# A change to a kernel

A Trainium2 kernel in Tile. Each change is traced through the code before it is run; then its result is given, and at the end why.

## The inputs

From the reference program:

~~~python
kernel_name = 'mk_decoder_preln_d1_seqx_r4_23ee3c'
~~~

The reference program's inputs, by name, type and shape:

~~~text
x: float32 [4, 512, 512]
ctx_512: float32 [4, 512, 128]
L0_attn_weight_qkv: float32 [3072, 512]
L0_attn_weight_proj: float32 [512, 2048]
L0_ffn_gate_w: float32 [8, 512]
L0_ffn_w1: float32 [8, 352, 512]
L0_ffn_w2: float32 [8, 352, 512]
L0_ffn_w3: float32 [8, 512, 352]
L0_ffn_sw1: float32 [704, 512]
L0_ffn_sw2: float32 [704, 512]
L0_ffn_sw3: float32 [512, 704]
~~~

## The kernel

This version passes the check below. Parts that the changes do not touch are left out, as marked.

~~~python
from contextlib import ExitStack
import concourse.bass as bass
import concourse.tile as tile
from concourse import mybir
from concourse.masks import make_causal_mask, make_identity
from concourse._compat import with_exitstack
F32 = mybir.dt.float32
BF16 = mybir.dt.bfloat16
AF = mybir.ActivationFunctionType
ALU = mybir.AluOpType
AX = mybir.AxisListType
PSUM = bass.MemoryType.PSUM
P = 128
B, S, HID = 4, 512, 512
NT = S // P
NC = HID // P
NKV, QPG, D = 4, 4, 128
XKV, XG, XD = 8, 4, 16
E, I = 8, 352
IS = 2 * I
NI = -(-IS // P)
TT = B * NT
NTILE = (2 * B * S + E * (P - 1)) // P
I32 = mybir.dt.int32
IC = [(0, 128), (128, 128), (256, 96)]
EPS = 1e-5
MASK = -3.0e38
@with_exitstack
def decoder_kernel(
# ... lines 30 to 32 left out
    cx: bass.AP,
    wqkvT: bass.AP,
    wprojT: bass.AP,
    gateT: bass.AP,
# ... lines 37 to 41 left out
    sw3T: bass.AP,
    out: bass.AP,
):
    nc = tc.nc
    const = ctx.enter_context(tc.tile_pool(name="const", bufs=1))
    xpool = ctx.enter_context(tc.tile_pool(name="xpool", bufs=1))
    small = ctx.enter_context(tc.tile_pool(name="small", bufs=4))
    ident = const.tile([P, P], F32, tag="ident", name="ident")
    make_identity(nc, ident)
    ident16 = const.tile([P, P], BF16, tag="ident16", name="ident16")
    nc.vector.tensor_copy(ident16, ident)
# ... lines 53 to 57 left out
    nc.gpsimd.memset(ones16, 1.0)
    tri16 = const.tile([P, P], BF16, tag="tri16", name="tri16")
    nc.gpsimd.affine_select(
        out=tri16,
        in_=ones16,
        compare_op=ALU.is_gt,
        fill=0.0,
        base=0,
        pattern=[[1, P]],
        channel_multiplier=-1,
    )
    column = const.tile([P, P], F32, tag="column", name="column")
    nc.gpsimd.iota(
        column,
        pattern=[[1, P]],
        base=0,
        channel_multiplier=0,
        allow_small_or_imprecise_dtypes=True,
    )
    back = const.tile([P, TT], F32, tag="back", name="back")
    nc.gpsimd.iota(
        back,
        pattern=[[1, TT]],
        base=-TT,
        channel_multiplier=0,
        allow_small_or_imprecise_dtypes=True,
    )
    rownum = const.tile([P, 1], F32, tag="rownum", name="rownum")
    nc.gpsimd.iota(
        rownum,
        pattern=[[0, 1]],
        base=0,
        channel_multiplier=1,
        allow_small_or_imprecise_dtypes=True,
    )
    mults = const.tile([P, E, TT], F32, tag="mults", name="mults")
    nc.gpsimd.iota(
        mults,
        pattern=[[0, E], [P, TT]],
        base=0,
        channel_multiplier=0,
        allow_small_or_imprecise_dtypes=True,
    )
    tileno = const.tile([P, NTILE, E], F32, tag="tileno", name="tileno")
    nc.gpsimd.iota(
        tileno,
        pattern=[[1, NTILE], [0, E]],
        base=0,
        channel_multiplier=0,
        allow_small_or_imprecise_dtypes=True,
    )
    mhalf = const.tile([P, NT], F32, tag="mhalf", name="mhalf")
    nc.gpsimd.memset(mhalf, -0.5)
    before = const.tile([P, E, E], F32, tag="before", name="before")
    nc.gpsimd.memset(before, 1.0)
    nc.gpsimd.affine_select(
        out=before,
        in_=before,
        compare_op=ALU.is_gt,
        fill=0.0,
        base=0,
        pattern=[[1, E], [-1, E]],
# ... lines 120 to 143 stand in the diff
            nc.tensor.transpose(t[:, c, :], src[:, c * P : (c + 1) * P], ident)
        copy(dst[:, :, s * P : (s + 1) * P], t)
    QSCALE = float(1.0 / D**0.5)
    OFF = [0, 128, 384, 768]
    late_pj = ctx.enter_context(ExitStack())
    pj = late_pj.enter_context(tc.tile_pool(name="proj", bufs=1, side="right"))
    with ExitStack() as ph:
        wp = ph.enter_context(tc.tile_pool(name="wattn", bufs=1))
        p2 = ph.enter_context(tc.tile_pool(name="a2", bufs=2))
        ps = ph.enter_context(tc.tile_pool(name="aps", bufs=2, space=PSUM))
        nc.sync.dma_start(xb[0], x[0].rearrange("(s p) d -> p s d", p=P))
        wqkv_v = wqkvT.rearrange("(c p) (g w) -> p c g w", p=P, g=NKV)
        wv = wp.tile([P, NC, NKV, D], F32, tag="wv", name="wv")
        for c in range(NC):
            nc.sync.dma_start(wv[:, c], wqkv_v[:, c, :, (QPG + 1) * D :])
        wqk, wpr = [], []
        for g in range(NKV):
            t = wp.tile([P, NC, (QPG + 1) * D], F32, tag=f"wqk{g}", name=f"wqk{g}")
            nc.sync.dma_start(t, wqkv_v[:, :, g, : (QPG + 1) * D])
            wqk.append(t)
            t = pj.tile([P, QPG, HID], F32, tag=f"wpr{g}", name=f"wpr{g}")
            nc.sync.dma_start(
                t,
                wprojT[g * QPG * D : (g + 1) * QPG * D].rearrange(
                    "(h p) d -> p h d", p=P
                ),
            )
            wpr.append(t)
            if g + 1 < B:
                nc.sync.dma_start(
                    xb[g + 1], x[g + 1].rearrange("(s p) d -> p s d", p=P)
                )
        def norm_and_v(b):
            xnT = p2.tile([P, NC, S], F32, tag="xnT", name=f"xnT{b}", bufs=1)
            xn = [
                p2.tile([P, HID], F32, tag="xn", name=f"xn{b}_{s}", bufs=4)
                for s in range(NT)
            ]
            layernorm(b, lambda s: xn[s])
            for s in range(NT):
                transpose_in(ps, xn[s], xnT, s, nc.scalar.copy)
            v = []
            for s in range(NT):
                pv = ps.tile([P, HID], F32, tag="mm", name=f"pv{b}_{s}")
                for c in range(NC):
                    nc.tensor.matmul(
                        pv,
                        lhsT=xnT[:, c, s * P : (s + 1) * P],
                        rhs=wv[:, c].rearrange("p g d -> p (g d)"),
                        start=c == 0,
                        stop=c == NC - 1,
                    )
                vt = p2.tile([P, NKV, D], F32, tag="v", name=f"v{b}_{s}", bufs=5)
                nc.scalar.copy(vt.rearrange("p g d -> p (g d)"), pv)
                v.append(vt)
            return xnT, v
        def project(b, g, h, xnT):
            pq = ps.tile([P, S], F32, tag="mm", name=f"pq{b}_{g}_{h}")
            for c in range(NC):
                nc.tensor.matmul(
                    pq,
                    lhsT=wqk[g][:, c, h * D : (h + 1) * D],
                    rhs=xnT[:, c, :],
                    start=c == 0,
                    stop=c == NC - 1,
                )
            if h == QPG:
                t = p2.tile([P, S], F32, tag="kT", name=f"kT{b}_{g}")
                nc.scalar.copy(t, pq)
            else:
                t = p2.tile([P, S], F32, tag="qT", name=f"qT{b}_{g}_{h}", bufs=3)
                nc.scalar.mul(t, pq, QSCALE)
            return t
        def softmax_rows(b, g, h, qT, kT):
            pr = p2.tile([P, 10 * P], F32, tag="pr", name=f"pr{b}_{g}_{h}")
            nmx = small.tile([P, NT], F32, tag="nmx", name=f"nmx{b}_{g}_{h}")
            sm = small.tile([P, NT], F32, tag="sm", name=f"sm{b}_{g}_{h}")
            for i in range(NT):
                n = (i + 1) * P
                sc = ps.tile([P, S], F32, tag="sc", name=f"sc{b}_{g}_{h}_{i}")
# ... lines 224 to 233 left out
                nc.vector.tensor_reduce(
                    nmx[:, i : i + 1], sc[:, :n], AX.X, ALU.max, negate=True
                )
                nc.scalar.activation(
                    pr[:, OFF[i] : OFF[i] + n],
                    sc[:, :n],
                    AF.Exp,
# ... lines 241 to 243 left out
            rs = small.tile([P, NT], F32, tag="rs", name=f"rs{b}_{g}_{h}")
            nc.vector.reciprocal(rs, sm)
            for i in range(NT):
                q = pr[:, OFF[i] : OFF[i] + (i + 1) * P]
                nc.vector.tensor_scalar(q, q, rs[:, i : i + 1], None, ALU.mult)
            return pr
        def attend(b, g, h, pr, v):
            prT = p2.tile([P, NT, S], F32, tag="prT", name=f"prT{b}_{g}_{h}", bufs=1)
            for i in range(NT):
                t = ps.tile([P, NC, P], F32, tag="t", name=f"tp{b}_{g}_{h}_{i}")
                for j in range(i + 1):
                    nc.tensor.transpose(
                        t[:, j, :], pr[:, OFF[i] + j * P : OFF[i] + (j + 1) * P], ident
                    )
                copy = nc.scalar.copy if i == 1 else nc.vector.tensor_copy
                copy(prT[:, : i + 1, i * P : (i + 1) * P], t[:, : i + 1, :])
            po = ps.tile([P, S], F32, tag="po", name=f"po{b}_{g}_{h}")
            for j in range(NT):
                nc.tensor.matmul(
                    po[:, j * P :],
                    lhsT=v[j][:, g, :],
                    rhs=prT[:, j, j * P :],
                    start=j == 0,
                    stop=j == NT - 1,
                )
            o = pj.tile([P, S], F32, tag="oT", name=f"oT{b}_{g}_{h}", bufs=NKV * QPG)
            nc.scalar.copy(o, po)
            return o
        def add_projection(b, g, outs):
            for s in range(NT):
                pj = ps.tile([P, HID], F32, tag="mm", name=f"pj{b}_{g}_{s}")
                for h in range(QPG):
                    nc.tensor.matmul(
                        pj,
                        lhsT=outs[h][:, s * P : (s + 1) * P],
                        rhs=wpr[g][:, h, :],
                        start=h == 0,
                        stop=h == QPG - 1,
                    )
                nc.vector.tensor_tensor(xb[b][:, s, :], pj, xb[b][:, s, :], ALU.add)
        late = None
        last_outs = []
        def finish(b, g, h, pr, v, outs):
            outs.append(attend(b, g, h, pr, v))
            if h == QPG - 1:
                if b == B - 1:
                    last_outs.append(outs)
                else:
                    add_projection(b, g, outs)
        for b in range(B):
            xnT, v = norm_and_v(b)
            for g in range(NKV):
                kT = project(b, g, QPG, xnT)
                outs = []
                for h in range(QPG):
                    qT = project(b, g, h, xnT)
                    pr = softmax_rows(b, g, h, qT, kT)
                    if late is not None:
                        finish(*late)
                    late = (b, g, h, pr, v, outs)
        finish(*late)
    fpool = ctx.enter_context(tc.tile_pool(name="ffn", bufs=1))
    dram = ctx.enter_context(tc.tile_pool(name="dram", bufs=1, space=bass.MemoryType.DRAM))
    normed = dram.tile([B * S + 1, HID], F32, tag="normed", name="normed")
    probs = fpool.tile([P, TT, E], F32, tag="probs", name="probs")
# ... lines 309 to 322 stand in the diff
        nonlocal sh, sw12, swl, sw3, hT
        sh = late_sh.enter_context(tc.tile_pool(name="shared", bufs=1, side="right"))
        sw12 = sh.tile([P, NC, 2, IS - HALF], F32, tag="sw12", name="sw12")
        swl = sh.tile([P, NC, 2, HALF], F32, tag="swl", name="swl")
# ... lines 327 to 338 stand in the diff
    def group(jobs, bank, name, operands, done):
        held = []
        for k, (lhsT, rhs) in enumerate(operands):
# ... lines 342 to 348 stand in the diff
                    done(held[0])
            jobs.append(job)
# ... lines 351 to 359 stand in the diff
        fn = fnTs[b]
        for j in range(NI - 1):
# ... lines 362 to 371 stand in the diff
                    bank,
                    f"sh{b}_{j}_{k}",
                    [
                        (sw12[:, c, k, j * P : (j + 1) * P], fn[:, c, :])
                        for c in range(NC)
                    ],
                    done,
# ... lines 379 to 389 stand in the diff
            jobs,
            bank,
            f"sh{b}_l",
            [(swl[:, c].rearrange("p k i -> p (k i)"), fn[:, c, :]) for c in range(NC)],
            both,
        )
        for s in range(NT):
            cols = slice(s * P, (s + 1) * P)
            group(
                jobs,
                bank,
                f"sy{b}_{s}",
                [(hT[j][:, cols], sw3[:, j, :]) for j in range(NI - 1)]
                + [(hT[NI - 1][HALF:, cols], sw3[HALF:, NI - 1, :])],
                add_to(b, s, True),
            )
        return jobs
    with ExitStack() as ph:
        p1 = ph.enter_context(tc.tile_pool(name="c1", bufs=1))
        p2 = ph.enter_context(tc.tile_pool(name="c2", bufs=2))
        ps = ph.enter_context(tc.tile_pool(name="cps", bufs=1, space=PSUM))
        NB = 4
        NU = B * XKV
        qTs = [p1.tile([P, S], F32, tag=f"qT{n}", name=f"cqT{n}") for n in range(NB)]
        kTs = [p1.tile([P, S], F32, tag=f"kT{n}", name=f"ckT{n}") for n in range(NB)]
        vpad = [
            p1.tile([P, NT, XKV, 32], F32, tag=f"vpad{n}", name=f"vpad{n}") for n in range(2)
# ... lines 417 to 439 stand in the diff
            return t[:, n * P : (n + 1) * P]
# ... lines 441 to 478 stand in the diff
            s, gp = divmod(step, 2)
            if step == 0:
                nmxs[n] = p2.tile([P, NT, XG], F32, tag="nmx", name=f"cnmx{n}")
            scs = [single(f"s1_{n}_{step}_{i}") for i in range(2)]
# ... lines 483 to 489 stand in the diff
                        start=True,
                        stop=True,
                    )
                )
# ... lines 494 to 513 stand in the diff
            q, k = qTs[n % NB], kTs[n % NB]
            t, gp = divmod(step, 2)
            scs = [
                ps.tile([P, S], F32, tag="s2", name=f"s2_{n}_{step}_{i}", bufs=3)
                for i in range(2)
            ]
            ws = [
                p2.tile([P, S], F32, tag="w", name=f"w{n}_{step}_{i}", bufs=10)
                for i in range(2)
            ]
# ... lines 524 to 530 stand in the diff
                        start=True,
                        stop=True,
                    )
# ... lines 534 to 545 stand in the diff
                    start=t == 0,
                    stop=t == NT - 1,
# ... lines 548 to 596 stand in the diff
                        start=c == 0,
# ... lines 598 to 636 stand in the diff
                bank,
                f"pl{s}",
                [
                    (last_outs[g][h][:, s * P : (s + 1) * P], wpr[g][:, h, :])
                    for g in range(NKV)
                    for h in range(QPG)
                ],
                add_to(B - 1, s),
            )
        def run(some, count):
            for job in some[:count]:
# ... lines 648 to 663 stand in the diff
                run(fill, len(fill))
                late_pj.close()
                open_shared()
            mm1, mm2, after = [], [], []
            if 0 <= m < NU:
                ws, exps = weights(m, mstep, mm2)
                after.append(exps)
            if n < NU:
                after.append(row_maxima(n, step, mm1))
            for j in range(2):
                for mm in (mm2, mm1):
                    if mm:
# ... lines 676 to 691 stand in the diff
                last = None
            if 0 < n <= NU and step == 0:
# ... lines 694 to 704 stand in the diff
                if mstep % 2 == 0:
                    held = ws
                else:
                    po = nextpo
# ... lines 709 to 728 stand in the diff
    w1all = wall.tile([P, E, NC, I], F32, tag="w1all", name="w1all")
    w2all = wall.tile([P, E, NC, I], F32, tag="w2all", name="w2all")
    slots, gains = [], []
    with ExitStack() as ph:
        ps = ph.enter_context(tc.tile_pool(name="dps", bufs=1, space=PSUM))
        pd = ph.enter_context(ExitStack())
        p2 = pd.enter_context(tc.tile_pool(name="d2", bufs=1))
        sel = p2.tile([P, TT, E], BF16, tag="sel", name="sel")
        nc.vector.tensor_scalar(sel, ranks, 1.5, None, ALU.is_lt)
        pos = ps.tile([P, TT, E], F32, tag="pos", name="pos")
        nc.tensor.matmul(pos, lhsT=tri16, rhs=sel, start=True, stop=False)
        for d in range(1, TT):
            nc.tensor.matmul(
                pos[:, d:, :],
                lhsT=ones16,
                rhs=sel[:, : TT - d, :],
                start=False,
                stop=d == TT - 1,
            )
        tot = ps.tile([P, E], F32, tag="tot", name="tot")
        for d in range(TT):
            nc.tensor.matmul(
                tot, lhsT=ones16, rhs=sel[:, d, :], start=d == 0, stop=d == TT - 1
            )
        full = p2.tile([P, E, TT], F32, tag="full", name="full")
        nc.vector.tensor_tensor(
            full, tot.unsqueeze(2).to_broadcast([P, E, TT]), mults, ALU.is_gt
        )
        ntile = p2.tile([P, E], F32, tag="ntile", name="ntile")
        nc.vector.tensor_reduce(ntile, full, AX.X, ALU.add)
        ahead = p2.tile([P, E, E], F32, tag="ahead", name="ahead")
        nc.vector.tensor_tensor(
            ahead, before, ntile.unsqueeze(1).to_broadcast([P, E, E]), ALU.mult
        )
        first = p2.tile([P, E], F32, tag="first", name="first")
        nc.vector.tensor_reduce(first, ahead, AX.X, ALU.add)
        end = p2.tile([P, E], F32, tag="end", name="end")
        nc.vector.tensor_tensor(end, first, ntile, ALU.add)
        past = p2.tile([P, NTILE, E], F32, tag="past", name="past")
        nc.vector.tensor_tensor(
            past, tileno, end.unsqueeze(1).to_broadcast([P, NTILE, E]), ALU.is_ge
        )
        whose = p2.tile([P, NTILE], F32, tag="whose", name="whose")
        nc.vector.tensor_reduce(whose, past, AX.X, ALU.add)
        owner = fpool.tile([P, NTILE], I32, tag="owner", name="owner")
        nc.vector.tensor_scalar(owner, whose, float(E - 1), None, ALU.min)
        nc.vector.tensor_scalar(first, first, float(P), None, ALU.mult)
        slot = p2.tile([P, TT, E], F32, tag="slot", name="slot")
        nc.vector.tensor_tensor(
            slot, pos, first.unsqueeze(1).to_broadcast([P, TT, E]), ALU.add
        )
        for k in range(2):
            mine = p2.tile([P, TT, E], F32, tag="mine", name=f"mine{k}")
            nc.vector.scalar_tensor_tensor(
                mine, ranks, float(k), slot, ALU.is_equal, ALU.mult
            )
            at = p2.tile([P, TT], F32, tag="at", name=f"at{k}")
            nc.vector.tensor_reduce(at, mine, AX.X, ALU.add)
            t = fpool.tile([P, TT], I32, tag=f"slots{k}", name=f"slots{k}")
            nc.vector.tensor_copy(t, at)
            slots.append(t)
            nc.vector.scalar_tensor_tensor(
                mine, ranks, float(k), probs, ALU.is_equal, ALU.mult
            )
            t = fpool.tile([P, TT], F32, tag=f"gains{k}", name=f"gains{k}")
            nc.vector.tensor_reduce(t, mine, AX.X, ALU.add)
# ... lines 795 to 799 left out
        parts = []
        for op, value in ((ALU.bitwise_and, P - 1), (ALU.arith_shift_right, 7)):
# ... lines 802 to 805 left out
            parts.append(f)
        place, tile_ = parts
        pick = ps.tile([P, 5, NTILE], F32, tag="pick", name="pick")
        tiles = tileno[:, :, 0]
        for k in range(2):
            half = slice(k * TT, (k + 1) * TT)
# ... lines 812 to 814 left out
            nc.vector.tensor_tensor(
                in_tile,
                tiles.unsqueeze(1).to_broadcast([P, TT, NTILE]),
                tile_[:, half].unsqueeze(2).to_broadcast([P, TT, NTILE]),
                ALU.is_equal,
            )
            nc.vector.tensor_tensor(
                at_place,
                column.unsqueeze(1).to_broadcast([P, TT, P]),
                place[:, half].unsqueeze(2).to_broadcast([P, TT, P]),
                ALU.is_equal,
            )
            nc.vector.tensor_scalar(nums[:, :, 0], in_tile, rownum, None, ALU.mult)
            nc.vector.tensor_tensor(
                nums[:, :, 1],
                in_tile,
                back.unsqueeze(2).to_broadcast([P, TT, NTILE]),
                ALU.mult,
            )
            rest = gains[k]
            for i in range(3):
                g = p2.tile([P, TT], BF16, tag=f"g{i}", name=f"g{k}_{i}")
                nc.vector.tensor_copy(g, rest)
                nc.vector.tensor_tensor(
                    nums[:, :, 2 + i],
                    in_tile,
                    g.unsqueeze(2).to_broadcast([P, TT, NTILE]),
                    ALU.mult,
                )
                if i < 2:
                    left = p2.tile([P, TT], F32, tag=f"left{i}", name=f"left{k}_{i}")
                    nc.vector.tensor_tensor(left, rest, g, ALU.subtract)
# ... lines 847 to 856 left out
        nc.vector.tensor_scalar(own, pick[:, 0], float(B * S), None, ALU.add)
        picked = fpool.tile([P, NTILE], I32, tag="picked", name="picked")
        nc.vector.scalar_tensor_tensor(picked, pick[:, 1], float(P), own, ALU.mult, ALU.add)
        gain = fpool.tile([P, NTILE], F32, tag="gain", name="gain")
        nc.vector.tensor_copy(gain, pick[:, 2])
        nc.vector.tensor_tensor(gain, pick[:, 3], gain, ALU.add)
        nc.vector.tensor_tensor(gain, pick[:, 4], gain, ALU.add)
        pd.close()
        rx = ctx.enter_context(tc.tile_pool(name="rx", bufs=2))
        for e in range(E):
            nc.sync.dma_start(w1all[:, e], w1T[e].rearrange("(c p) i -> p c i", p=P))
            nc.sync.dma_start(w2all[:, e], w2T[e].rearrange("(c p) i -> p c i", p=P))
        for job in shared_jobs(
            B - 1, lambda name: ps.tile([P, S], F32, tag="fill", name=name, bufs=4)
        ):
            job()
    late_sh.close()
    rows = out.rearrange("b s d -> (b s) d")
    with ExitStack() as ph:
        wl = ph.enter_context(tc.tile_pool(name="wall3", bufs=1, side="right"))
        p2 = ph.enter_context(tc.tile_pool(name="r2", bufs=2))
        ps = ph.enter_context(tc.tile_pool(name="rps", bufs=2, space=PSUM))
        w3all = wl.tile([P, E, len(IC), HID], F32, tag="w3all", name="w3all")
        for e in range(E):
# ... lines 881 to 884 left out
        def enter(t):
            xg = rx.tile([P, HID], F32, tag="xg", name=f"xg{t}", bufs=4)
            nc.gpsimd.indirect_dma_start(
                out=xg,
                out_offset=None,
                in_=normed,
                in_offset=bass.IndirectOffsetOnAxis(ap=picked[:, t : t + 1], axis=0),
            )
            xT = rx.tile([P, NC, P], F32, tag="xT", name=f"xT{t}")
            transpose_in(ps, xg, xT, 0, nc.scalar.copy)
            loads, (e,) = nc.values_load_multi_w_load_instructions(
                owner[0:1, t : t + 1],
                engines=[mybir.EngineType.PE],
                min_val=0,
                max_val=E - 1,
                skip_runtime_bounds_check_because="a count of at most E - 1 by its minimum",
                bass_reorder=False,
            )
            for i in loads:
                tc.keep_in_program_order(i)
            h1 = ps.tile([P, I], F32, tag="h1", name=f"h1_{t}")
            h2 = ps.tile([P, I], F32, tag="h2", name=f"h2_{t}")
            for h, w in ((h1, w1all), (h2, w2all)):
                for c in range(NC):
                    nc.tensor.matmul(
                        h,
                        lhsT=xT[:, c, :],
                        rhs=w[:, e, c, :],
                        start=c == 0,
                        stop=c == NC - 1,
                    )
            sl = p2.tile([P, I], F32, tag="sl", name=f"sl{t}")
            nc.scalar.activation(sl, h1, AF.Silu)
            hm = p2.tile([P, I], F32, tag="hm", name=f"hm{t}", bufs=BEHIND + 2)
            nc.vector.tensor_tensor(hm, h2, sl, ALU.mult)
            return t, e, hm
        def leave(t, e, hm):
            ht = ps.tile([P, len(IC), P], F32, tag="ht", name=f"ht{t}", bufs=1)
            for ic, (i0, m) in enumerate(IC):
                nc.tensor.transpose(ht[:m, ic, :], hm[:, i0 : i0 + m], ident)
            hT = p2.tile([P, len(IC), P], F32, tag="hT", name=f"hT{t}")
            nc.vector.tensor_copy(hT[:, 0:2, :], ht[:, 0:2, :])
            nc.vector.tensor_copy(hT[: I - 256, 2, :], ht[: I - 256, 2, :])
            y = ps.tile([P, HID], F32, tag="y", name=f"y{t}", bufs=1)
            for ic, (_, m) in enumerate(IC):
                nc.tensor.matmul(
                    y,
                    lhsT=hT[:m, ic, :],
# ... lines 933 to 937 left out
            nc.scalar.activation(yo, y, AF.Copy, scale=gain[:, t : t + 1])
            nc.gpsimd.indirect_dma_start(
# ... lines 940 to 943 left out
                bounds_check=B * S - 1,
                oob_is_err=False,
                compute_op=ALU.add,
# ... lines 947 to 949 left out
        for t in range(NTILE):
            late.append(enter(t))
# ... lines 952 to 967 left out
):
# ... lines 969 to 971 left out
    laid = {
        "x": x,
        "cx": ctx_512,
        "wqkvT": np.swapaxes(L0_attn_weight_qkv, 0, 1),
        "wprojT": np.swapaxes(L0_attn_weight_proj, 0, 1),
        "gateT": np.swapaxes(L0_ffn_gate_w, 0, 1),
# ... lines 978 to 982 left out
        "sw3T": np.swapaxes(L0_ffn_sw3, 0, 1),
    }
    nc = bacc.Bacc("TRN2", target_bir_lowering=False, num_devices=1)
    arrays, args = {}, []
    for name, a in laid.items():
        a = np.ascontiguousarray(a)
        arrays[f"in_{name}"] = a
        args.append(
            nc.dram_tensor(
# ... lines 992 to 994 left out
    args.append(nc.dram_tensor("out_0", (B, S, HID), F32, kind="ExternalOutput").ap())
    with tile.TileContext(nc) as tc:
        decoder_kernel(tc, *args)
    r = run_bass_kernel_spmd(nc, [arrays], core_ids=[0])
    return r.results[0]["out_0"]
~~~

## The check

Each version is built for the chip and then run in the instruction-level simulator with its race detector on. The run must end, and the outputs must be finite and agree with the reference within bounds. A version can fail by a data race, a semaphore race, a deadlock, NaN or inf, wrong values, a read of memory that it has not written, or a refusal by the build. The simulator fills memory that was never written with NaN and refuses most reads of bytes that still belong to an earlier tile. Tile gives a tile its slot at its first write; tiles of one tag take their slots in the order in which the code first writes them, while other ready work may be reordered; a deadlock over slots is found when the kernel is built. The race detector takes semaphore waits and drains, with what follows from them, as order. Queue order serves between TensorE's matmuls and transposes, except in the row-tile case below; on another engine it does not order a compute instruction's write after an earlier compute instruction's read, whatever the distance. It also counts as data races, when nothing orders them, two engines on one PSUM bank and 32-partition quadrant, reads included; two matmuls from different row tiles of one tiling mode into one bank and quadrant; and two Pool instructions in which different Q7 cores both read or both write the same 16 partitions, the cores being counted from each operand's start partition. A wait on an engine's compute instruction covers its earlier compute instructions. Most reads of SBUF or PSUM bytes last written under another tensor's name are refused, padding included.

## Change 1, to the kernel above

~~~diff
--- before.py
+++ after.py
@@ -120,24 +120,29 @@
         channel_multiplier=0,
     )
     xb = [xpool.tile([P, NT, HID], F32, tag=f"x{b}", name=f"x{b}") for b in range(B)]
-    def layernorm(b, dst, engine=nc.vector):
+    def norm_parts(b, dst, vector, gpsimd, engine):
         mv = small.tile([P, NT, 2], F32, tag="mv", name=f"mv{b}")
-        for s in range(NT):
+        def moments(s):
             st = small.tile([P, 6], F32, tag="st", name=f"st{b}_{s}")
-            nc.vector.bn_stats(st, xb[b][:, s, :])
-            nc.vector.bn_aggr(mv[:, s, :], st)
-        rstd = small.tile([P, NT], F32, tag="rstd", name=f"rstd{b}")
-        nc.vector.tensor_scalar(rstd, mv[:, :, 1], EPS, None, ALU.add)
-        nc.gpsimd.tensor_tensor(rstd, rstd, mhalf, ALU.pow)
-        for s in range(NT):
-            engine.tensor_scalar(
-                dst(s),
-                xb[b][:, s, :],
-                mv[:, s, 0:1],
-                rstd[:, s : s + 1],
-                ALU.subtract,
-                ALU.mult,
-            )
+            vector.bn_stats(st, xb[b][:, s, :])
+            vector.bn_aggr(mv[:, s, :], st)
+        def apply():
+            rstd = small.tile([P, NT], F32, tag="rstd", name=f"rstd{b}")
+            vector.tensor_scalar(rstd, mv[:, :, 1], EPS, None, ALU.add)
+            gpsimd.tensor_tensor(rstd, rstd, mhalf, ALU.pow)
+            for s in range(NT):
+                engine.tensor_scalar(
+                    dst(s),
+                    xb[b][:, s, :],
+                    mv[:, s, 0:1],
+                    rstd[:, s : s + 1],
+                    ALU.subtract,
+                    ALU.mult,
+                )
+        return [lambda s=s: moments(s) for s in range(NT)] + [apply]
+    def layernorm(b, dst):
+        for part in norm_parts(b, dst, nc.vector, nc.gpsimd, nc.vector):
+            part()
     def transpose_in(ps, src, dst, s, copy):
         t = ps.tile([P, NC, P], F32, tag="t", name="t")
         for c in range(NC):
@@ -309,14 +314,19 @@
     ranks = fpool.tile([P, TT, E], F32, tag="ranks", name="ranks")
     gate = fpool.tile([P, NC, E], F32, tag="gate", name="gate")
     pinned = False
-    def matmul(*args, **kw):
-        i = nc.tensor.matmul(*args, **kw)
-        if pinned:
-            tc.keep_in_program_order(i)
-    def transpose(*args, **kw):
-        i = nc.tensor.transpose(*args, **kw)
-        if pinned:
-            tc.keep_in_program_order(i)
+    class Ordered:
+        def __init__(self, engine):
+            self.engine = engine
+        def __getattr__(self, name):
+            def call(*args, **kw):
+                i = getattr(self.engine, name)(*args, **kw)
+                if pinned:
+                    tc.keep_in_program_order(i)
+                return i
+            return call
+    tensor, vector, scalar, gpsimd, sync = (
+        Ordered(e) for e in (nc.tensor, nc.vector, nc.scalar, nc.gpsimd, nc.sync)
+    )
     HALF = P // 2
     late_sh = ctx.enter_context(ExitStack())
     def open_shared():
@@ -327,12 +337,12 @@
         sw3 = sh.tile([P, NI, HID], F32, tag="sw3", name="sw3")
         for k, w in enumerate((sw1T, sw2T)):
             w = w.rearrange("(c p) i -> p c i", p=P)
-            nc.sync.dma_start(sw12[:, :, k, :], w[:, :, : IS - HALF])
-            nc.sync.dma_start(swl[:, :, k, :], w[:, :, IS - HALF :])
-        nc.sync.dma_start(
+            sync.dma_start(sw12[:, :, k, :], w[:, :, : IS - HALF])
+            sync.dma_start(swl[:, :, k, :], w[:, :, IS - HALF :])
+        sync.dma_start(
             sw3[:, : NI - 1, :], sw3T[: IS - HALF].rearrange("(c p) d -> p c d", p=P)
         )
-        nc.sync.dma_start(sw3[HALF:, NI - 1, :], sw3T[IS - HALF :])
+        sync.dma_start(sw3[HALF:, NI - 1, :], sw3T[IS - HALF :])
         hT = [sh.tile([P, S], F32, tag=f"hT{j}", name=f"shT{j}") for j in range(NI)]
     sh = sw12 = swl = sw3 = hT = None
     fnTs = {}
@@ -342,7 +352,7 @@
             def job(k=k, lhsT=lhsT, rhs=rhs):
                 if k == 0:
                     held.append(bank(name))
-                matmul(
+                tensor.matmul(
                     held[0], lhsT=lhsT, rhs=rhs, start=k == 0, stop=k == len(operands) - 1
                 )
                 if k == len(operands) - 1:
@@ -351,9 +361,9 @@
     def add_to(b, s, store=False):
         def add(t):
             xs = xb[b][:, s, :]
-            nc.vector.tensor_tensor(xs, t, xs, ALU.add)
+            vector.tensor_tensor(xs, t, xs, ALU.add)
             if store:
-                nc.sync.dma_start(out[b, s * P : (s + 1) * P, :], xs)
+                sync.dma_start(out[b, s * P : (s + 1) * P, :], xs)
         return add
     def shared_jobs(b, bank):
         jobs = []
@@ -362,10 +372,10 @@
             sl = []
             def gate_(t, j=j, sl=sl):
                 sl.append(sh.tile([P, S], F32, tag="sl", name=f"sl{b}_{j}", bufs=2))
-                nc.scalar.activation(sl[0], t, AF.Tanh, scale=0.5)
-                nc.vector.scalar_tensor_tensor(sl[0], sl[0], 1.0, t, ALU.add, ALU.mult)
+                scalar.activation(sl[0], t, AF.Tanh, scale=0.5)
+                vector.scalar_tensor_tensor(sl[0], sl[0], 1.0, t, ALU.add, ALU.mult)
             def mul(t, j=j, sl=sl):
-                nc.vector.scalar_tensor_tensor(hT[j], t, 0.5, sl[0], ALU.mult, ALU.mult)
+                vector.scalar_tensor_tensor(hT[j], t, 0.5, sl[0], ALU.mult, ALU.mult)
             for k, done in enumerate((gate_, mul)):
                 group(
                     jobs,
@@ -379,11 +389,11 @@
                 )
         def both(t):
             sl = sh.tile([P, S], F32, tag="sl", name=f"sl{b}_l", bufs=2)
-            nc.scalar.activation(sl[:HALF], t[:HALF], AF.Tanh, scale=0.5)
-            nc.vector.scalar_tensor_tensor(
+            scalar.activation(sl[:HALF], t[:HALF], AF.Tanh, scale=0.5)
+            vector.scalar_tensor_tensor(
                 sl[HALF:], sl[:HALF], 1.0, t[:HALF], ALU.add, ALU.mult
             )
-            nc.vector.scalar_tensor_tensor(
+            vector.scalar_tensor_tensor(
                 hT[NI - 1][HALF:], t[HALF:], 0.5, sl[HALF:], ALU.mult, ALU.mult
             )
         group(
@@ -417,23 +427,23 @@
         ]
         rows0 = p1.tile([XG, S], F32, tag="rows0", name="rows0")
         rows1 = p1.tile([XG, S], F32, tag="rows1", name="rows1")
-        nc.gpsimd.memset(rows0, 0.0)
-        nc.gpsimd.memset(rows1, 1.0)
-        nc.sync.dma_start(normed[B * S : B * S + 1], rows0[0:1, :])
+        gpsimd.memset(rows0, 0.0)
+        gpsimd.memset(rows1, 1.0)
+        sync.dma_start(normed[B * S : B * S + 1], rows0[0:1, :])
         for t in qTs + kTs + vpad:
-            nc.gpsimd.memset(t, 0.0)
+            gpsimd.memset(t, 0.0)
         for t in vpad:
-            nc.gpsimd.memset(t[:, :, :, XD : XD + 1], 1.0)
+            gpsimd.memset(t[:, :, :, XD : XD + 1], 1.0)
         def heads(t):
             return t.rearrange("(h r) s -> h r s", r=32)
         for t in kTs:
-            nc.sync.dma_start(heads(t)[:, XD, :], rows1)
+            sync.dma_start(heads(t)[:, XD, :], rows1)
         ctxs = []
         for b in range(B):
             t = p1.tile([P, NT, XKV * XD], F32, tag=f"ctx{b}", name=f"ctx{b}")
-            nc.sync.dma_start(t, cx[b].rearrange("(s p) d -> p s d", p=P))
+            sync.dma_start(t, cx[b].rearrange("(s p) d -> p s d", p=P))
             ctxs.append(t)
-        nc.sync.dma_start(gate, gateT.rearrange("(c p) e -> p c e", p=P))
+        sync.dma_start(gate, gateT.rearrange("(c p) e -> p c e", p=P))
         def single(name):
             return ps.tile([P, S], F32, tag="s1", name=name, bufs=3)
         def quarter(t, n):
@@ -441,38 +451,41 @@
         xnTs, ctxTs = {}, {}
         def enter(b):
             xn = p2.tile([P, NT, HID], F32, tag="xn", name=f"cxn{b}", bufs=1)
-            layernorm(b, lambda s: xn[:, s, :], nc.vector if b == 0 else nc.gpsimd)
-            nc.gpsimd.tensor_copy(
-                vpad[b % 2][:, :, :, 0:XD],
-                ctxs[b].rearrange("p s (k d) -> p s k d", d=XD),
+            parts = norm_parts(
+                b, lambda s: xn[:, s, :], vector, gpsimd, vector if b == 0 else gpsimd
             )
             ctxT = p2.tile([P, S], F32, tag="ctxT", name=f"ctxT{b}", bufs=1)
             xnT = p2.tile([P, NC, S], F32, tag="xnT", name=f"cxnT{b}", bufs=1)
             ctxTs[b], xnTs[b] = ctxT, xnT
+            def values():
+                gpsimd.tensor_copy(
+                    vpad[b % 2][:, :, :, 0:XD],
+                    ctxs[b].rearrange("p s (k d) -> p s k d", d=XD),
+                )
             def keys():
                 t = single(f"tc{b}")
                 for s in range(NT):
-                    transpose(quarter(t, s), ctxs[b][:, s, :], ident)
-                nc.scalar.copy(ctxT, t)
+                    tensor.transpose(quarter(t, s), ctxs[b][:, s, :], ident)
+                scalar.copy(ctxT, t)
             def tokens(s):
                 t = single(f"tx{b}_{s}")
                 for c in range(NC):
-                    transpose(quarter(t, c), xn[:, s, c * P : (c + 1) * P], ident)
-                nc.scalar.copy(
+                    tensor.transpose(quarter(t, c), xn[:, s, c * P : (c + 1) * P], ident)
+                scalar.copy(
                     xnT[:, :, s * P : (s + 1) * P],
                     t.rearrange("p (c d) -> p c d", c=NC),
                 )
-            return [keys] + [lambda s=s: tokens(s) for s in range(NT)]
+            return parts + [values], [keys] + [lambda s=s: tokens(s) for s in range(NT)]
         def prepare(n):
             b, kv = divmod(n, XKV)
             q, k = heads(qTs[n % NB]), heads(kTs[n % NB])
             r = (kv % 2) * 64
-            nc.sync.dma_start(q[:, XD, :], rows0)
+            sync.dma_start(q[:, XD, :], rows0)
             for h in range(XG):
-                nc.sync.dma_start(
+                sync.dma_start(
                     q[h, 0:XD, :], xnTs[b][r + h * XD : r + (h + 1) * XD, kv // 2, :]
                 )
-                nc.sync.dma_start(k[h, 0:XD, :], ctxTs[b][kv * XD : (kv + 1) * XD, :])
+                sync.dma_start(k[h, 0:XD, :], ctxTs[b][kv * XD : (kv + 1) * XD, :])
         nmxs = {}
         def row_maxima(n, step, mm):
             q, k = qTs[n % NB], kTs[n % NB]
@@ -483,7 +496,7 @@
             for i in range(2):
                 r = 32 * (2 * gp + i)
                 mm.append(
-                    lambda i=i, r=r: matmul(
+                    lambda i=i, r=r: tensor.matmul(
                         scs[i],
                         lhsT=q[r : r + 32, s * P : (s + 1) * P],
                         rhs=k[r : r + 32, :],
@@ -494,20 +507,20 @@
             def reduce():
                 for i in range(2):
                     h = 2 * gp + i
-                    nc.vector.tensor_reduce(
+                    vector.tensor_reduce(
                         nmxs[n][:, s, h : h + 1], scs[i], AX.X, ALU.max, negate=True
                     )
             return reduce
         def shift(n):
             t = single(f"tm{n}")
-            transpose(
+            tensor.transpose(
                 t[: NT * XG, 0:P], nmxs.pop(n).rearrange("p s h -> p (s h)"), ident
             )
             m = p2.tile([NT * XG, P], F32, tag="m", name=f"cm{n}")
-            nc.vector.tensor_copy(m, t[: NT * XG, 0:P])
+            vector.tensor_copy(m, t[: NT * XG, 0:P])
             q = heads(qTs[n % NB])
             for s in range(NT):
-                nc.sync.dma_start(
+                sync.dma_start(
                     q[:, XD, s * P : (s + 1) * P], m[s * XG : (s + 1) * XG, :]
                 )
         def weights(n, step, mm):
@@ -524,7 +537,7 @@
             for i in range(2):
                 r = 32 * (2 * gp + i)
                 mm.append(
-                    lambda i=i, r=r: matmul(
+                    lambda i=i, r=r: tensor.matmul(
                         scs[i],
                         lhsT=k[r : r + 32, t * P : (t + 1) * P],
                         rhs=q[r : r + 32, :],
@@ -534,12 +547,12 @@
                 )
             def exps():
                 for i in range(2):
-                    nc.scalar.activation(ws[i], scs[i], AF.Exp, scale=1.0 / XD**0.5)
+                    scalar.activation(ws[i], scs[i], AF.Exp, scale=1.0 / XD**0.5)
             return ws, exps
         def gather(n, po, ws, t):
             b, kv = divmod(n, XKV)
             for h in range(XG):
-                matmul(
+                tensor.matmul(
                     po[32 * h : 32 * (h + 1), :],
                     lhsT=vpad[b % 2][:, t, kv, :],
                     rhs=ws[h],
@@ -548,49 +561,53 @@
                 )
         def take(n, po):
             oT = p2.tile([P, S], F32, tag="oT", name=f"coT{n}")
-            nc.scalar.copy(oT, po)
+            scalar.copy(oT, po)
             return oT
         def add_heads(n, oT):
             b, kv = divmod(n, XKV)
             t = single(f"to{n}")
             for s in range(NT):
-                transpose(quarter(t, s), oT[:, s * P : (s + 1) * P], ident)
+                tensor.transpose(quarter(t, s), oT[:, s * P : (s + 1) * P], ident)
             t = t.rearrange("p (s g d) -> p s g d", s=NT, d=32)
             rs = p2.tile([P, NT, XG], F32, tag="rs", name=f"crs{n}")
-            nc.vector.reciprocal(rs, t[:, :, :, XD])
+            vector.reciprocal(rs, t[:, :, :, XD])
             o = p2.tile([P, NT, XG, XD], F32, tag="o", name=f"co{n}")
-            nc.vector.tensor_tensor(
+            vector.tensor_tensor(
                 o,
                 t[:, :, :, 0:XD],
                 rs.unsqueeze(3).to_broadcast([P, NT, XG, XD]),
                 ALU.mult,
             )
             xs = xb[b][:, :, kv * 64 : (kv + 1) * 64]
-            nc.gpsimd.tensor_tensor(xs, xs, o.rearrange("p s g d -> p s (g d)"), ALU.add)
+            gpsimd.tensor_tensor(xs, xs, o.rearrange("p s g d -> p s (g d)"), ALU.add)
         def route(b):
             xn = p2.tile([P, NT, HID], F32, tag="xn", name=f"fxn{b}", bufs=1)
-            fnTs[b] = sh.tile([P, NC, S], F32, tag="fnT", name=f"fnT{b}")
-            layernorm(b, lambda s: xn[:, s, :], nc.vector if b == B - 1 else nc.gpsimd)
-            nc.sync.dma_start(
-                normed[b * S : (b + 1) * S].rearrange("(s p) d -> p s d", p=P), xn
+            parts = norm_parts(
+                b, lambda s: xn[:, s, :], vector, gpsimd, vector if b == B - 1 else gpsimd
             )
             def tokens(s):
+                if s == 0:
+                    fnTs[b] = sh.tile([P, NC, S], F32, tag="fnT", name=f"fnT{b}")
                 t = single(f"tf{b}_{s}")
                 for c in range(NC):
-                    transpose(quarter(t, c), xn[:, s, c * P : (c + 1) * P], ident)
-                nc.scalar.copy(
+                    tensor.transpose(quarter(t, c), xn[:, s, c * P : (c + 1) * P], ident)
+                scalar.copy(
                     fnTs[b][:, :, s * P : (s + 1) * P],
                     t.rearrange("p (c d) -> p c d", c=NC),
                 )
-            return [lambda s=s: tokens(s) for s in range(NT)]
-        def logits(b):
+                if s == NT - 1:
+                    sync.dma_start(
+                        normed[b * S : (b + 1) * S].rearrange("(s p) d -> p s d", p=P), xn
+                    )
+            return parts, [lambda s=s: tokens(s) for s in range(NT)]
+        def logits(b, bank, then):
             held = []
             def part(s):
                 if s == 0:
                     t = bank(f"lg{b}")[:, 0 : NT * E]
                     held.append(t.rearrange("p (s e) -> p s e", e=E))
                 for c in range(NC):
-                    matmul(
+                    tensor.matmul(
                         held[0][:, s, :],
                         lhsT=fnTs[b][:, c, s * P : (s + 1) * P],
                         rhs=gate[:, c, :],
@@ -598,39 +615,45 @@
                         stop=c == NC - 1,
                     )
                 if s == NT - 1:
-                    choose(b, held[0])
+                    then(held[0])
             return [lambda s=s: part(s) for s in range(NT)]
         def choose(b, lg):
+            full = [P, NT, E, E]
             mx = small.tile([P, NT], F32, tag="gmx", name=f"gmx{b}")
-            nc.vector.tensor_reduce(mx, lg, AX.X, ALU.max)
             pb = small.tile([P, NT, E], F32, tag="pb", name=f"pb{b}")
-            nc.vector.tensor_tensor(
-                pb, lg, mx.unsqueeze(2).to_broadcast([P, NT, E]), ALU.subtract
-            )
-            nc.scalar.activation(pb, pb, AF.Exp)
-            nc.vector.tensor_reduce(mx, pb, AX.X, ALU.add)
-            nc.vector.reciprocal(mx, mx)
-            nc.vector.tensor_tensor(
-                pb, pb, mx.unsqueeze(2).to_broadcast([P, NT, E]), ALU.mult
-            )
-            full = [P, NT, E, E]
+            gt = small.tile(full, F32, tag="gt", name=f"gt{b}", bufs=1)
+            ge = small.tile(full, F32, tag="ge", name=f"ge{b}", bufs=1)
             mine = pb.unsqueeze(3).to_broadcast(full)
             theirs = pb.unsqueeze(2).to_broadcast(full)
-            gt = small.tile(full, F32, tag="gt", name=f"gt{b}", bufs=1)
-            ge = small.tile(full, F32, tag="ge", name=f"ge{b}", bufs=1)
-            nc.vector.tensor_tensor(gt, theirs, mine, ALU.is_gt)
-            nc.vector.tensor_tensor(ge, theirs, mine, ALU.is_ge)
-            nc.vector.tensor_tensor(
-                ge, ge, before.unsqueeze(1).to_broadcast(full), ALU.mult
-            )
-            nc.vector.tensor_tensor(gt, gt, ge, ALU.max)
-            mine = slice(b * NT, (b + 1) * NT)
-            nc.vector.tensor_reduce(ranks[:, mine, :], gt, AX.X, ALU.add)
-            nc.vector.tensor_copy(probs[:, mine, :], pb)
+            these = slice(b * NT, (b + 1) * NT)
+            def exp():
+                vector.tensor_reduce(mx, lg, AX.X, ALU.max)
+                vector.tensor_tensor(
+                    pb, lg, mx.unsqueeze(2).to_broadcast([P, NT, E]), ALU.subtract
+                )
+                scalar.activation(pb, pb, AF.Exp)
+            def divide():
+                vector.tensor_reduce(mx, pb, AX.X, ALU.add)
+                vector.reciprocal(mx, mx)
+                vector.tensor_tensor(
+                    pb, pb, mx.unsqueeze(2).to_broadcast([P, NT, E]), ALU.mult
+                )
+                vector.tensor_copy(probs[:, these, :], pb)
+            def compare():
+                vector.tensor_tensor(gt, theirs, mine, ALU.is_gt)
+                vector.tensor_tensor(ge, theirs, mine, ALU.is_ge)
+            def count():
+                vector.tensor_tensor(
+                    ge, ge, before.unsqueeze(1).to_broadcast(full), ALU.mult
+                )
+                vector.tensor_tensor(gt, gt, ge, ALU.max)
+                vector.tensor_reduce(ranks[:, these, :], gt, AX.X, ALU.add)
+            exp()
+            return [divide, compare, count]
         LAG = 11
         def bank(name):
             return ps.tile([P, S], F32, tag="fill", name=name)
-        jobs, fill, po, last, oT, due = [], [], None, None, None, 0
+        jobs, fill, po, last, oT = [], [], None, None, None
         for s in range(NT):
             group(
                 fill,
@@ -648,16 +671,16 @@
                 if job is not None:
                     job()
             del some[:count]
+        moments, turn = enter(0)
+        run(moments, len(moments))
         pinned = True
-        first = enter(0)
         run(fill, 8)
-        while first:
-            run(first, 1)
+        while turn:
+            run(turn, 1)
             run(fill, 1)
         prepare(0)
         run(fill, 4)
-        entering, late_mm = [], None
-        for i in range(NU * 8 + LAG + 6):
+        for i in range(NU * 8 + LAG + 4):
             n, step = divmod(i, 8)
             m, mstep = divmod(i - LAG, 8)
             if i == 8 * XKV:
@@ -676,16 +699,14 @@
                         mm[j]()
             for f in after:
                 f()
-            if m < 0 or n >= NU:
+            if m < 0:
+                run(fill, 1)
+            elif i < 8 * XKV:
+                if mstep % 4 == 0 or len(fill) > 8 * XKV - i:
+                    run(fill, 2)
+            elif mstep % 2 == 0 or n >= NU:
                 run(fill, 2)
-            elif mstep % 2 == 0:
-                if i < 8 * XKV:
-                    run(fill, -(-2 * len(fill) // (8 * XKV - i)))
-                else:
-                    due += 9 if fill else 0
-                    run(fill, due // 4)
-                    due %= 4
-            if m >= 0 and last is not None and mstep % 2 == 1:
+            if last is not None and mstep % 2 == 1:
                 gather(*last)
                 if last[3] == NT - 1:
                     oT = (last[0], take(last[0], last[1]))
@@ -694,11 +715,14 @@
                 shift(n - 1)
             if n < NU - 1 and step == 3:
                 prepare(n + 1)
-            if n < NU and n // XKV + 1 < B:
-                if n % XKV == XKV - 3 and step == 1:
-                    entering = enter(n // XKV + 1)
-                if n % XKV == XKV - 1 or n % XKV == XKV - 2 and step >= 6:
-                    run(entering, 1)
+            b, u = divmod(n, XKV)
+            if b < B - 1:
+                if u == XKV - 3 and step == 0:
+                    moments, turn = enter(b + 1)
+                if u >= XKV - 3 and moments:
+                    run(moments, 1)
+                if u == XKV - 1 or u == XKV - 2 and step >= 6:
+                    run(turn, 1)
             if 0 <= m < NU:
                 if mstep == 0:
                     nextpo = ps.tile([P, S], F32, tag="po", name=f"cpo{m}")
@@ -709,20 +733,29 @@
                     last = (m, po, held + ws, mstep // 2)
             if oT is not None and mstep == 3:
                 add_heads(*oT)
-                if oT[0] % XKV == XKV - 1:
+                if oT[0] % XKV == XKV - 1 and oT[0] < NU - 1:
                     b = oT[0] // XKV
-                    if b == B - 1:
-                        pinned = False
-                    jobs += [None] * 3 + route(b)
+                    parts, tokens = route(b)
+                    jobs += parts + [None] * 4
+                    for job in tokens:
+                        jobs += [job, None]
                     def more(b=b):
-                        fill.extend(logits(b))
-                        if b < B - 1:
-                            fill.extend(shared_jobs(b, bank))
+                        fill.extend(logits(b, bank, lambda lg: jobs.extend(choose(b, lg))))
+                        fill.extend(shared_jobs(b, bank))
                     jobs.append(more)
                 oT = None
-            if jobs and mstep % 2 == 0:
-                run(jobs, 1)
+            run(jobs, 1)
         run(jobs, len(jobs))
+        parts, tokens = route(B - 1)
+        run(parts, len(parts))
+        run(fill, len(fill) - 16)
+        for job in tokens:
+            job()
+            run(fill, 2)
+        chosen = []
+        for job in logits(B - 1, single, lambda lg: chosen.extend(choose(B - 1, lg))):
+            job()
+        run(chosen, len(chosen))
         run(fill, len(fill))
         pinned = False
     wall = ctx.enter_context(tc.tile_pool(name="wall", bufs=1))
~~~

### Trace

1. Hunks in diff order.
   - `layernorm` becomes `norm_parts` (four `moments`, one `apply`) plus a wrapper; tags `mv`, `st`, `rstd`.
   - `matmul`/`transpose` become a class `Ordered` over five engines, pinning each instruction while `pinned`.
   - `open_shared`, `group`, `add_to`, `shared_jobs`, `both` and phase C's `nc.*` calls use those wrappers.
   - `enter` returns two lists: moments/apply/values, and keys/tokens (`xn`, `ctxT`, `xnT`, `vpad`).
   - `route` returns `parts, tokens`; `fnT` is created in `tokens(0)`, and the `normed` store moves to `tokens(3)`.
   - `logits` takes `bank` and `then`; `choose` runs `exp` at once and returns three jobs.
   - The loop ends at `NU * 8 + LAG + 4`, with new pacing of `fill`, `jobs`, `moments`, `turn`.
   - Batch 3's routing moves behind the loop, still pinned.

2. Names and closures. `pinned` is a local of `decoder_kernel`, read by `call` through the enclosing scope, so later assignments are seen. `__getattr__` fires only for missing names, so `self.engine` resolves. `more(b=b)` binds `b`, and its inner lambda uses that parameter, so the loop's `b, u = divmod(n, XKV)` cannot change it. `norm_parts` takes its engines as arguments, so phase A's `layernorm` does not need the wrappers early. The body of `tc.keep_in_program_order` is not printed. It already took PE instructions, and now it takes those of other engines and DMAs; nothing printed forbids that.

3. Can pinning every engine deadlock? Every data dependency points back in program order. A cycle over slots needs a tile whose first write comes at or before, in the code, the last access to the tile whose slot it takes. So each rotating tag is to be counted.

4. Is the last unit still finished? For unit u, `last` with t = 3 is set at m = u, mstep 7. The gather and `take` come at m = u + 1, mstep 1, and `add_heads` at mstep 3. With `i - 11 = 8*(u+1) + 3` and u = 31, i = 270. The range is 256 + 15 = 271, so i = 270 is its last trip. Unit 31 is added, and `oT[0] < NU - 1` leaves its routing to the code behind the loop.

5. Timing of `route(b)`, with T = 64(b+1): `add_heads` falls at i = T+14. `jobs` gets 5 + 4 + 8 + 1 = 18 entries, one per trip from T+14. So `apply` is at T+18, token 0 at T+23, token 3 at T+29, `more` at T+31.

6. Tag `xn`, one slot. For u = 5 step 0, `enter(b+1)` falls at 64b+40; its apply is at 64b+44 and values at 64b+45. `fxn(b-1)` is last read by token 3's transposes and the `normed` DMA at 64b+29, before 64b+44. `cxn(b+1)` is last read by its token 3. `turn` runs at u = 6 steps 6 and 7 and u = 7 steps 0, 1, 2, so at 64b+58, before `fxn(b)`'s first write at 64b+82. Closed by these counts.

7. `ctxT` and `xnT`, one slot each. `keys` first writes `ctxT(b+1)` at u = 6 step 6. The last reader of the old one is `prepare(8b+7)`, issued at u = 6 step 3. `prepare` for the first unit of b+1 is at u = 7 step 3, after token 3 at step 2. Both directions hold.

8. `vpad[b % 2]`. Values for b+1 are written at 64b+45. The last gather of batch b-1 (unit 8b-1) is at m = 8b, mstep 1, i = 64b+12. The first use for b+1 is later. No old value is overwritten early.

9. `fnT`, one slot: does `tokens(0)` of batch b+1 come before a reader of `fnT(b)`? This is the tight place. Per batch, `fill` gets 4 logits jobs, 5*2*4 = 40 gate/up jobs, 4 of the `swl` group and 4*6 = 24 `sy` jobs: 72, of which the first 48 read `fnT`. From i = 64, `mstep % 2 == 0` means odd i, two jobs each, before `run(jobs, 1)` in the same trip.
   - b = 0: extended at 95; runs 97 to 151 are 28, so 56 jobs. Token 0 of batch 1 is at 151. 56 ≥ 48.
   - By 159, four more runs leave 72 - 64 = 8. Batch 1 makes 80. Runs 161 to 215 do 56 = 8 + 48. Token 0 of batch 2 is at 215, and that trip's fill run comes first. All 48 are done, exactly.
   - By 223, 16 remain; batch 2 makes 88. Runs 225 to 255: 16, so 32 jobs. At i = 256 to 270 `n >= NU` gives 15 runs, 30 jobs. 62 done, 26 left: 2 readers and 24 `sy`.

10. Behind the loop: `run(fill, len(fill) - 16)` runs 10 jobs, which include the 2 readers. Then `tokens` of batch 3 writes `fnT`. The remaining 16 are `sy` jobs, which read `hT` and `sw3`. No reader is left behind the write. The count is positive, so the slice is what it seems.

11. The bank `fill`, one slot. `logits` holds it over four adjacent fill jobs; in `choose`, only `exp()` reads `lg`, and it runs inside the last of them. `divide`, `compare`, `count` read `pb`, `mx`, `gt`, `ge`. So the next `fill` tile's matmul waits only on earlier instructions. Logits groups in one bank run one after another; the PSUM page of the Trainium skill says a first matmul clears bits and not data, so finished columns stay.

12. Deferred `choose` jobs: `mine` and `theirs` are views of `pb` formed before its write, not reads. `exp` writes `pb` before `divide` reads it. The slice is renamed `these`, so `compare` does not see a slice as `mine`. `gt`/`ge` have one slot, and `count(b)` runs a few trips after logits, long before the next batch. For b = 2, job 20 of 88 is at i = 243, inside the loop; batch 3's jobs run in `run(chosen, len(chosen))`.

13. `s1`, three slots: two score tiles are written by `mm1` and reduced in `after` within one trip; `shift`, `tokens`, `add_heads` each write and read theirs at once. Batch 3's logits use `single` with no other s1 tile between. `s2` likewise, with `exps`. For `w`, at an odd mstep 4 (`last`) + 2 (`held`) + 2 new = 8 of 10.

14. Banks: s1 3, s2 3, fill 1, po 1 = 8, unchanged. Row-tile score matmuls still go to a separate bank per `i`, and a slot's next matmul waits on its reader. `po` of unit m is first written at mstep 3, after `take` at mstep 1.

15. Data order. `xb[3]` needs the `pl` additions: i = 64 flushes `fill` before `late_pj.close()`, and `enter(3)` is at 168. `add_to(..., True)` changes `xb[b]` only in `sy` jobs, after `apply` has read it. `open_shared`'s pinned loads wait for proj readers that stand earlier. The `normed` store still precedes the indirect read in the code, on a tracked tile.

16. End of pinning: `pinned = False` follows the last fill. `shared_jobs(B - 1)` finds `fnTs[3]` set, `sh` still open, and first writes of `sl` in code order.

17. Weighing: the riskiest new access is the first write of `fnT` for batch 2 at i = 215, closed by `run(fill, 2)` standing before `run(jobs, 1)` with exactly 48 readers done. The other tags have slack, engines are unchanged, and no space grows. What remains is the unseen behaviour of pinning on other engines. A pass is forecast.

Verdict before the run: it passes the check (chance of passing: 84 in 100).

### Result

The version passed the check.

## Why change 1 passed

A near version deadlocked:

~~~text
DeadlockException: Deadlock detected!
Tile lg3_10873 (needed by I-10874, InstMatmult from kernel.py::322) is waiting for a slot of tag 'fill' of pool 'cps' (bufs=1); all of that tag's slots are held by sy2_2_10861.
If the tiles on a line above must be live at the same time, raise bufs= for their tag or give some of them another tag.
  line 1028, in kernel: with tile.TileContext(nc) as tc:
~~~

From that version to this one:

~~~diff
--- before.py
+++ after.py
@@ -601,5 +601,5 @@
                     )
             return parts, [lambda s=s: tokens(s) for s in range(NT)]
-        def logits(b, then):
+        def logits(b, bank, then):
             held = []
             def part(s):
@@ -649,5 +649,6 @@
                 vector.tensor_tensor(gt, gt, ge, ALU.max)
                 vector.tensor_reduce(ranks[:, these, :], gt, AX.X, ALU.add)
-            return [exp, divide, compare, count]
+            exp()
+            return [divide, compare, count]
         LAG = 11
         def bank(name):
@@ -680,5 +681,5 @@
         prepare(0)
         run(fill, 4)
-        for i in range(NU * 8 + LAG + 1):
+        for i in range(NU * 8 + LAG + 4):
             n, step = divmod(i, 8)
             m, mstep = divmod(i - LAG, 8)
@@ -717,7 +718,7 @@
             b, u = divmod(n, XKV)
             if b < B - 1:
-                if u == XKV - 4 and step == 0:
+                if u == XKV - 3 and step == 0:
                     moments, turn = enter(b + 1)
-                if u >= XKV - 4 and moments:
+                if u >= XKV - 3 and moments:
                     run(moments, 1)
                 if u == XKV - 1 or u == XKV - 2 and step >= 6:
@@ -731,5 +732,5 @@
                     po = nextpo
                     last = (m, po, held + ws, mstep // 2)
-            if oT is not None and (mstep == 3 or m == NU):
+            if oT is not None and mstep == 3:
                 add_heads(*oT)
                 if oT[0] % XKV == XKV - 1 and oT[0] < NU - 1:
@@ -740,5 +741,5 @@
                         jobs += [job, None]
                     def more(b=b):
-                        fill.extend(logits(b, lambda lg: jobs.extend(choose(b, lg))))
+                        fill.extend(logits(b, bank, lambda lg: jobs.extend(choose(b, lg))))
                         fill.extend(shared_jobs(b, bank))
                     jobs.append(more)
@@ -753,5 +754,5 @@
             run(fill, 2)
         chosen = []
-        for job in logits(B - 1, lambda lg: chosen.extend(choose(B - 1, lg))):
+        for job in logits(B - 1, single, lambda lg: chosen.extend(choose(B - 1, lg))):
             job()
         run(chosen, len(chosen))
~~~

The place where this could most easily have broken is batch 3's logits behind the loop, run while another accumulation group is half done. `run(fill, len(fill) - 16)` leaves 16 of batch 2's `sy` jobs. Four tokens with `run(fill, 2)` each take 8 of them.

One `sy` group has `NI` = 6 matmuls, and a batch has 24. So 16 of the 24 are done: `sy2_0` and `sy2_1` are complete, and `sy2_2` has 4 of 6. `sy2_2` therefore still holds the only `fill` slot, and its last two matmuls and its `add` stand after the logits in the code.

The passing version gives these logits another tag: `logits(B - 1, single, ...)` takes an `s1` slot, of which there are three. The logits then run, and the `sy` jobs finish in the last `run(fill, len(fill))`.

In the near version `logits(b, then)` has no `bank` argument, so its `bank(f"lg{b}")` is the `fill` one. `lg3` waits for `sy2_2`'s slot, while program order (`pinned` is still True) keeps `sy2_2`'s remaining matmuls behind `lg3`. The message names exactly these two tiles. The rule comes from the code and the message: a slot frees only after the old tile's last accessor, and pinned instructions keep their order. The build stopped there, so no program reached a chip.

The trace in hindsight. The forecast was right. Steps 9 to 11 and 13 carry it: 16 `sy` jobs remain behind the loop, and batch 3's logits "use `single`".

Recounted: `more` at T+31, 56 jobs by 151 and by 215, 26 left after 270, 18 `jobs` entries, 8 of 10 `w` slots, 8 banks.

The gap is that step 13 closes `single` only by `s1` slack. It does not say that `sy2_2` stands open with 4 of 6 matmuls done, which makes the choice necessary. The riskiest access named, `fnT` at 215, is tight but is not where the near version broke.

Step 2 rested on the unprinted body of `tc.keep_in_program_order`; the result settles that pinning the other engines builds and runs here.

To carry over. When pinned work is interleaved by job counts, work out which accumulation group stands half done at each point where other code takes a tile. If that tile shares a one-slot tag with the open group and its first write is pinned ahead of the group's remaining matmuls, the build deadlocks.
